# A change to a kernel

A Trainium2 kernel in Tile for eight cores. Each change is traced through the code before it is run; then its result is given, and at the end why.

## The inputs

From the reference program:

~~~python
kernel_name = 'mk_sandwich_d1_jaxref_r8_dc7ed8'
~~~

The reference program's inputs, by name, type and shape, before any split over the cores:

~~~text
L0_attn_x: bfloat16 [16, 256, 128]
L0_attn_Wq: bfloat16 [8, 128, 16]
L0_attn_bq: bfloat16 [8, 16]
L0_attn_Wk: bfloat16 [8, 128, 16]
L0_attn_bk: bfloat16 [8, 16]
L0_attn_Wv: bfloat16 [8, 128, 16]
L0_attn_bv: bfloat16 [8, 16]
L0_attn_Wc2q: bfloat16 [8, 16, 8]
L0_attn_bc2q: bfloat16 [8, 8]
L0_attn_Wo: bfloat16 [128, 128]
L0_attn_bo: bfloat16 [128]
L0_attn_g1: bfloat16 [128]
L0_attn_beta1: bfloat16 [128]
L0_attn_g2: bfloat16 [128]
L0_attn_beta2: bfloat16 [128]
L0_attn_W1: bfloat16 [128, 512]
L0_attn_b1: bfloat16 [512]
L0_attn_Wm: bfloat16 [512, 8]
L0_attn_bm: bfloat16 [8]
L0_attn_Wqo: bfloat16 [8, 512]
L0_attn_bqo: bfloat16 [512]
L0_attn_W2: bfloat16 [512, 128]
L0_attn_b2: bfloat16 [128]
L0_ffn_gate_w: bfloat16 [128, 8]
L0_ffn_w1: bfloat16 [8, 128, 512]
L0_ffn_b1: bfloat16 [8, 512]
L0_ffn_w2: bfloat16 [8, 512, 128]
L0_ffn_b2: bfloat16 [8, 128]
~~~

## The kernel

This version passes the check below. Parts that the changes do not touch are left out, as marked.

~~~python
import random
from contextlib import ExitStack
from concourse import mybir, bass
from concourse.libnrt import PhysicalAddress, get_dma_mask_from_physical, logical_to_physical_core_id
AF = mybir.ActivationFunctionType
ALU = mybir.AluOpType
AX = mybir.AxisListType
BF = mybir.dt.bfloat16
F32 = mybir.dt.float32
F16 = mybir.dt.float16
U32 = mybir.dt.uint32
ENG = mybir.EngineType
LN_EPS = 1e-5
BIG = -30000.0
PI = 3.141592653589793
MAGIC = 12582912.0
MAXBIG = 4
CAP = 80
DUMP = True
RS = 128.0 ** -0.5
class Lazy:
    def __init__(self, pt, path=()):
        self.pt, self.path = pt, path
    def __getitem__(self, k):
        return Lazy(self.pt, self.path + (("__getitem__", (k,), {}),))
    def rearrange(self, *a, **k):
        return Lazy(self.pt, self.path + (("rearrange", a, k),))
    def on(self, ap):
        for name, a, k in self.path:
            ap = getattr(ap, name)(*a, **k)
        return ap
class PT:
    def __init__(self, kind, shape, dt):
        self.kind, self.shape, self.dt = kind, shape, dt
        self.n, self.atomic = 0, True
    def __getitem__(self, k):
        return Lazy(self)[k]
    def view(self, tile):
        n = 1
        for d in self.shape[1:]:
            n *= d
        ap = tile[0:self.shape[0]]
# ... lines 43 to 50 left out
def span(ap):
    sz = 2 if ap.dtype in (BF, F16) else 4
    dims = [list(d) for d in ap.ap]
    ps = dims[0][0] or 1
    lo = ap.offset % ps if dims[0][1] > 1 else ap.offset
    hi = lo + sum(d[0] * (d[1] - 1) for d in dims[1:]) + 1
    return lo * sz, hi * sz
class Op:
    __slots__ = ("eng", "meth", "a", "k", "reads", "writes", "dur", "lat", "preds", "succs", "npred", "ready", "prio", "pts", "ph", "table", "i", "boost", "calls", "grp", "tmin", "alts", "cols", "label")
class Sched:
    def __init__(self, nc, tiles):
        self.nc, self.tiles = nc, tiles
        self.ops, self.hist = [], {}
# ... lines 64 to 66 left out
        self.ph = 0
        self.boost = 0.0
# ... lines 69 to 75 left out
    def proxy(self, eng):
        return Proxy(self, eng)
# ... lines 78 to 83 left out
        op.ph = k.pop("ph", None)
        op.table = None
        op.boost = self.boost
# ... lines 87 to 163 left out
            alts = [("V", "tensor_scalar", (), dict(out=k["out"], in0=k["in_"], scalar1=k["scale"], scalar2=None, op0=ALU.mult)),
                    ("A", "activation", (), dict(kk, func=AF.Copy, scale=k["scale"]))]
        else:
            kk = {"out": k["out"], "in_": k["in_"]}
            alts = [("V", "tensor_copy", (), kk), ("A", "copy", (), kk)]
            if not ps:
                alts.append(("G", "tensor_copy", (), kk))
# ... lines 171 to 189 left out
    def cost(self, op, o, i, items):
        def n(ap):
            r = 1
            for d in ap.shape[1:]:
                r *= d
            return r
        ps = any(isinstance(v, Lazy) for _, v in items)
        N = max([n(x) for x in (o, i) if x is not None] or [1])
        if op.eng == "V":
# ... lines 199 to 203 left out
            if op.meth == "tensor_reduce":
                N = n(i)
# ... lines 206 to 372 left out
    def flush(self, n=400):
# ... lines 374 to 377 left out
        def attempt(par, lab, jit):
            nonlocal best, err
            try:
                p = self.plan(par, lab, jit)
            except RuntimeError as ex:
                err = ex
                return
            if best is None or p[0] <= best[0][0]:
                best = (p, par, lab, jit)
# ... lines 387 to 416 left out
        for o in order:
# ... lines 418 to 420 left out
            if o.eng == "T":
                for _ in range(junk.get(id(o), 0)):
                    self.nc.tensor.matmul(self.junk[0], lhsT=self.junk[1], rhs=self.junk[2][:, 0:256], start=True, stop=True)
            def res(v):
                return v.on(v.pt.view(self.tiles[v.pt.kind][slot[v.pt]])) if isinstance(v, Lazy) else v
            eng = {"V": self.nc.vector, "A": self.nc.scalar, "G": self.nc.gpsimd, "T": self.nc.tensor, "S": self.nc.sync}[o.eng]
# ... lines 427 to 459 left out
class Proxy:
    def __init__(self, sched, eng):
        self._s, self._e = sched, eng
    def __getattr__(self, meth):
        def call(*a, **k):
            self._s.record(self._e, meth, a, k)
        return call
def input_shard_spec():
    return {"L0_attn_x": (("core_a", "core_b", "hbm"), None, None)}
def kernel(tc, ins, outs):
    nc = tc.nc
    I = {k.replace("L0_attn_", "a_").replace("L0_ffn_", "f_"): v[tuple(slice(None) for _ in v.shape)] for k, v in ins.items()}
    out = outs[0][:, :, :]
    with tc.sbuf_pool(name="c", bufs=1) as cp, tc.sbuf_pool(name="w", bufs=2) as wp, \
# ... lines 474 to 476 left out
        def ct(shape, dt, name):
            return cp.tile(shape, dt, name=name)
        tiles = {"sm": [psm.tile([128, 512], F32, name="sm%d" % i)[:] for i in range(7)]}
        jp = psm.tile([128, 512], F32, name="junk")
        sc = Sched(nc, tiles)
        V, A, G, T, SY, X = (sc.proxy(e) for e in "VAGTSX")
        cnt = [0]
        jw = cp.tile([128, 512], BF, name="jw")
        nc.gpsimd.memset(jw[:], 0.0)
        sc.junk = (jp[:, 0:256], jw[:, 0:128], jw[:])
# ... lines 487 to 489 left out
        def wt(shape, dt, name):
            cnt[0] += 1
            return cp.tile(shape, dt, name="%s_%d" % (name, cnt[0]))
        def sm(shape, dt=F32):
            return PT("sm", shape, dt)
        full = sm
        nbig = [0]
        def big():
            p = PT("sm", [128, 512], F32)
            nbig[0] += 1
            p.n = nbig[0]
            return p
        LNEXP, SILU, GELU = "natural_log_exp_and_others", "silu_and_others", "gelu_and_others"
        SETS = {AF.Ln: (LNEXP,), AF.Exp: (LNEXP,), AF.Sin: (SILU,), AF.Tanh: (SILU, GELU), AF.Gelu: (GELU,)}
        def act(out, in_, func, ph=None, **kw):
            if func in SETS:
                assert ph is not None
                A.activation(out=out, in_=in_, func=func, ph=ph, **kw)
                sc.ops[-1].table = SETS[func]
            else:
                A.activation(out=out, in_=in_, func=func, **kw)
# ... lines 511 to 518 left out
        X.memset(out=rb[:], value=0.0)
        X.memset(out=rbc[:], value=0.0)
# ... lines 521 to 537 left out
        X.memset(out=rows[:], value=0.0)
        G.dma_start(out=rows[0:1, 0:128], in_=I["a_beta2"].unsqueeze(0))
        G.dma_start(out=rows[0:1, 128:256], in_=I["a_bo"].unsqueeze(0))
        G.dma_start(out=rows[0:1, 256:264], in_=I["a_bm"].unsqueeze(0))
        bcs = ct([128, 2, 4], BF, "bcs")
        G.dma_start(out=bcs[:, 0], in_=I["a_b1"].rearrange("(p k) -> p k", k=4))
        G.dma_start(out=bcs[:, 1], in_=I["a_bqo"].rearrange("(p k) -> p k", k=4))
# ... lines 545 to 554 left out
        b1r = ct([128, 128], BF, "b1r")
        b2r = ct([128, 1024], BF, "b2r")
        w1 = ct([128, 8, 512], BF, "w1")
        w2 = ct([128, 8, 4, 128], BF, "w2")
        X.memset(out=b1r[:], value=0.0)
        X.memset(out=b2r[:], value=0.0)
# ... lines 561 to 566 left out
        idf = ct([128, 128], F32, "idf")
        G.memset(idf[:], 1.0)
        G.affine_select(out=idf[:], in_=idf[:], compare_op=ALU.is_equal, fill=0.0, base=0, pattern=[[-1, 128]], channel_multiplier=1)
        ones = ct([128, 256], BF, "ones")
        X.memset(out=ones[:], value=1.0)
        mones = ct([128, 128], BF, "mones")
        X.memset(out=mones[:], value=-1.0)
# ... lines 574 to 577 left out
        mhalf = ct([128, 2], F32, "mhalf")
        V.memset(mhalf[:], -0.5)
        qkn = ct([128, 2, 2, 16, 32], BF, "qkn")
        wqp = ct([128, 2, 8, 32], BF, "wqp")
        rbp = ct([128, 2, 8, 32], BF, "rbp")
        X.memset(out=wqp[:], value=0.0)
        X.memset(out=rbp[:], value=0.0)
        X.memset(out=qkn[:, 0], value=0.0)
        X.memset(out=qkn[:, 1], value=0.0)
        idb = ct([128, 128], BF, "idb")
        V.tensor_copy(out=idb[:], in_=idf[:])
        msk = ct([128, 8], F32, "msk")
        V.tensor_reduce(out=msk[:], in_=idf[:].rearrange("p (n d) -> p n d", d=16), axis=AX.X, op=ALU.add)
        V1 = ct([128, 2, 2, 8, 17], BF, "V1")
        V.memset(V1[:, :, :, :, 16:17], 1.0)
        iot = ct([128, 8], F32, "iot")
        G.iota(iot[:], pattern=[[1, 8]], base=0, channel_multiplier=0, allow_small_or_imprecise_dtypes=True)
        io16 = ct([128, 8 * CAP], F16, "io16")
        G.iota(io16[:], pattern=[[1, 8 * CAP]], base=0, channel_multiplier=0, allow_small_or_imprecise_dtypes=True)
        slot = ct([128, 8], F32, "slot")
        G.iota(slot[:], pattern=[[CAP, 8]], base=0, channel_multiplier=1, allow_small_or_imprecise_dtypes=True)
        ecap = ct([128, 2, 8], BF, "ecap")
        for t in range(2):
            G.iota(ecap[:, t], pattern=[[CAP, 8]], base=0, channel_multiplier=0, allow_small_or_imprecise_dtypes=True)
        upp = ct([128, 128], BF, "upp")
        G.affine_select(out=upp[:], in_=ones[:, 0:128], compare_op=ALU.is_gt, fill=0.0, base=0, pattern=[[1, 128]], channel_multiplier=-1)
        n10 = ct([128, 1], F32, "n10")
        V.tensor_scalar(out=n10[:], in0=idf[:, 10:11], scalar1=-1.0, scalar2=1.0, op0=ALU.mult, op1=ALU.add)
        CC = ct([128, 264], F32, "CC")
        G.tensor_scalar(out=CC[:, 0:128], in0=idf[:], scalar1=-1.0 / 128, scalar2=None, op0=ALU.add)
        K = {}
        flag = ct([1, 1], mybir.dt.int32, "flag")
        V.memset(flag[:], 0)
        def fold1():
            bd = ct([128, 8, 8], BF, "bd")
            V.tensor_tensor(out=bd[:], in0=wc[:].unsqueeze(1).to_broadcast([128, 8, 8]),
                            in1=msk[:].unsqueeze(2).to_broadcast([128, 8, 8]), op=ALU.mult)
            bdf = bd[:].rearrange("p n q -> p (n q)")
            pT = sm([128, 2, 128], BF)
            T.transpose(out=pT[:, 0], in_=wqd[:].rearrange("p n d -> p (n d)"), identity=idb[:])
            T.transpose(out=pT[:, 1], in_=wkd[:].rearrange("p n d -> p (n d)"), identity=idb[:])
            wT = ct([128, 2, 128], BF, "wT")
            X.copy(out=wT[:], in_=pT[:])
            yield 0.8
            pc = sm([128, 2])
            for j in range(2):
                T.matmul(pc[:, j:j + 1], lhsT=rb[:, j].rearrange("p n d -> p (n d)"), rhs=ones[:, 0:1], start=True, stop=True)
            bcol = ct([128, 2], BF, "bcol")
            X.copy(out=bcol[:], in_=pc[:])
            pw = sm([128, 2, 64])
            for j in range(2):
                T.matmul(pw[:, j], lhsT=wT[:, j], rhs=bdf, start=True, stop=True)
            wqk = ct([128, 128], BF, "wqk")
            X.copy(out=wqk[:], in_=pw[:].rearrange("p a b -> p (a b)"))
            yield 0.6
            pr = sm([1, 2, 64])
            for j in range(2):
                T.matmul(pr[:, j], lhsT=bcol[:, j:j + 1], rhs=bdf, start=True, stop=False)
                T.matmul(pr[:, j], lhsT=ones[:, 0:1], rhs=rbc[:], start=False, stop=True)
            rqk = ct([128, 128], BF, "rqk")
            X.memset(out=rqk[:], value=0.0)
            V.tensor_copy(out=rqk[0:1, :], in_=pr[:].rearrange("p a b -> p (a b)"))
            K["wqk"], K["rqk"] = wqk, rqk
            X.copy(out=wqp[:, 0, :, 0:16], in_=wqd[:])
            X.copy(out=wqp[:, 1, :, 0:16], in_=wkd[:])
            X.copy(out=rbp[0:1, :, :, 0:16], in_=rb[0:1])
        nc.scalar.preload_act_table_set(LNEXP)
        sc.table = LNEXP
# ... lines 646 to 648 left out
        st = [dict() for _ in range(2)]
        res = ct([128, 2, 2, 128], BF, "res")
        gat = [ct([128, 8, 256], BF, "gat%d" % s) for s in range(2)]
        coll = []
        def enter():
            coll.append(late.enter_context(tc.collective(replica_groups=[list(range(8))], shared_outs=[g_[:] for g_ in gat], sems=2)))
        def phys_of(arm, rank):
            return logical_to_physical_core_id(arm.logical - arm.logical % 8 + rank, arm.node_id_4)
        def send(s):
            cc = coll[0]
            for arm in tc.SwitchCoreId([ENG.Pool]):
                rank = arm.logical % 8
                me = arm.pa.phys
                if rank == 0:
                    cc.wait_entry_barrier(synchronizes=[gat[s][:]])
                    n = sum(bin(get_dma_mask_from_physical(phys_of(arm, r), me)).count("1") for r in range(1, 8))
                    cc.wait_inc(cc.sems[s], n, acquire=[gat[s][:]])
                else:
                    root = phys_of(arm, 0)
                    pa = PhysicalAddress.from_phys(root, node_id=arm.pa.node_id)
                    cc.remote_dma(gat[s][:, rank, :], res[:, s].rearrange("p t d -> p (t d)"), remote_sem=cc.sems[s],
                                  pid=pa.pnc, routing_id=pa.rid, dma_engine_mask=get_dma_mask_from_physical(me, root))
            ov = out.rearrange("(r s) (p t) d -> p r s (t d)", s=2, t=2)
            nc.sync.dma_start(out=ov[:, 0, s], in_=res[:, s].rearrange("p t d -> p (t d)"))
            nc.sync.dma_start(out=ov[:, 1:8, s], in_=gat[s][:, 1:8])
        def pow_rstd(ve, name):
            r = wt([128, 2], F32, name)
            G.tensor_scalar(out=r[:], in0=ve, scalar1=LN_EPS, scalar2=None, op0=ALU.add)
            G.tensor_tensor(out=r[:], in0=r[:], in1=mhalf[:], op=ALU.pow)
            return r
        def sumsq(src, name, psum=False):
            v = wt([128, 2], F32, name)
            j0 = wt([128, 128], BF, name + "j0")
            j1 = wt([128, 128], BF, name + "j1")
            if psum:
                act(j0[:], src(0), AF.Square, scale=RS, accum_out=v[:, 0:1])
            else:
                V.scalar_tensor_tensor(out=j0[:], in0=src(0), scalar=1.0 / 128, in1=src(0), op0=ALU.mult, op1=ALU.mult, accum_out=v[:, 0:1])
            act(j1[:], src(1), AF.Square, scale=RS, accum_out=v[:, 1:2])
            return v
        def stage_a(s):
            S = st[s]
# ... lines 691 to 702 left out
            for t in range(2):
                V.tensor_scalar(out=xb[:, t], in0=x[:, s, t], scalar1=mv[:, t, 0:1], scalar2=r[:, t:t + 1],
                                op0=ALU.subtract, op1=ALU.mult)
            xc = ct([128, 2, 128], F32, "xc%d" % s)
            xn = ct([128, 2, 128], F32, "xn%d" % s)
            for t in range(2):
                G.tensor_scalar(out=xc[:, t], in0=x[:, s, t], scalar1=mv[:, t, 0:1], scalar2=None, op0=ALU.subtract)
            for t in range(2):
                G.tensor_scalar(out=xn[:, t], in0=xc[:, t], scalar1=r[:, t:t + 1], scalar2=None, op0=ALU.mult)
            S["xn"], S["xc"], S["mu0"] = xn, xc, mv
            pt = sm([128, 2, 128], BF)
            for t in range(2):
                T.transpose(out=pt[:, t], in_=xb[:, t], identity=idb[:])
            yield 0.6
            xT = ct([128, 256], BF, "xT%d" % s)
            X.copy(out=xT[:], in_=pt[:].rearrange("p a b -> p (a b)"))
            S["xT"] = xT
            yield 0.3
            pq = sm([128, 2, 128])
            for t in range(2):
                T.matmul(pq[:, t], lhsT=xT[:, 128 * t:128 * t + 128], rhs=K["wqk"][:], start=True, stop=False)
                T.matmul(pq[:, t], lhsT=ones[:, 0:128], rhs=K["rqk"][:], start=False, stop=True)
            sq = wt([128, 256], F32, "sq")
            act(sq[:], pq[:].rearrange("p a b -> p (a b)"), AF.Square)
            yield 0.6
            ssq = ct([128, 32], F32, "ssq%d" % s)
            V.tensor_reduce(out=ssq[:], in_=sq[:].rearrange("p (g q) -> p g q", q=8), axis=AX.X, op=ALU.add)
            S["ssq"] = ssq
            lr = wt([128, 32], F32, "lr")
            rn = wt([128, 32], F32, "rn")
            act(lr[:], ssq[:], AF.Ln, ph=0)
            act(rn[:], lr[:], AF.Exp, ph=0, scale=-0.5)
            yield 1.0
            V.tensor_tensor(out=qkn[:, s, :, :, 0:8],
                            in0=pq[:].rearrange("p t (g q) -> p t g q", q=8),
                            in1=rn[:].rearrange("p (t g) -> p t g", t=2).unsqueeze(3).to_broadcast([128, 2, 16, 8]),
                            op=ALU.mult)
            QK = ct([128, 2, 2, 256], BF, "QK%d" % s)
            for j in range(2):
                for g in range(2):
                    pp = sm([128, 256])
                    T.matmul(pp[:], lhsT=wqp[:, j, 4 * g:4 * g + 4].rearrange("p n d -> p (n d)"), rhs=xT[:],
                             start=True, stop=False)
                    T.matmul(pp[:], lhsT=rbp[:, j, 4 * g:4 * g + 4].rearrange("p n d -> p (n d)"),
                             rhs=ones[:], start=False, stop=True)
                    X.scale(out=QK[:, j, g], in_=pp[:], scale=(1.0, 2.5)[j == 0])
            yield 0.5
            pn = sm([128, 4, 2, 128], BF)
            for c in (0, 2, 1, 3):
                for t in range(2):
                    T.transpose(out=pn[:, c, t], in_=qkn[:, s, t, 4 * c:4 * c + 4].rearrange("p g q -> p (g q)"), identity=idb[:])
            nT = ct([128, 4, 256], BF, "nT%d" % s)
            X.copy(out=nT[:, 0:4:2], in_=pn[:, 0:4:2].rearrange("p c t k -> p c (t k)"))
            X.copy(out=nT[:, 1:4:2], in_=pn[:, 1:4:2].rearrange("p c t k -> p c (t k)"))
            S["nT"] = nT
            yield 0.7
            S["QK"] = QK
            pv = sm([128, 2, 128])
            for t in range(2):
                T.matmul(pv[:, t], lhsT=xT[:, 128 * t:128 * t + 128], rhs=wvd[:].rearrange("p n d -> p (n d)"),
                         start=True, stop=True)
            X.copy(out=V1[:, s, :, :, 0:16], in_=pv[:].rearrange("p t (n d) -> p t n d", d=16))
        def stage_b(s):
            S = st[s]
# ... lines 767 to 786 left out
        def stage_c(s):
            S = st[s]
            QK, qw = S["QK"], S["qw"]
            P = ct([128, 8, 512], BF, "P%d" % s)
            S["P"] = P
            for hp in range(4):
                pcs = [big(), big()]
                sc.grp += 1
                for hh in range(2):
                    T.matmul(pcs[hh][:], lhsT=idb[:], rhs=qw[:, 2 * hp + hh], start=True, stop=False)
                for t in range(2):
                    for hh in range(2):
                        h = 2 * hp + hh
                        g, i = h // 4, h % 4
                        T.matmul(pcs[hh][:, 256 * t:256 * t + 256],
                                 lhsT=QK[32 * i:32 * i + 16, 1, g, 128 * t:128 * t + 128],
                                 rhs=QK[32 * i:32 * i + 16, 0, g, :], start=False, stop=(t == 1))
                sc.grp += 1
                for hh in range(2):
                    act(P[:, 2 * hp + hh], pcs[hh][:], AF.Exp, ph=2 + 2 * s, scale=0.05)
                yield 1.1
        def stage_d(s):
            S = st[s]
            P = S["P"]
            py = full([128, 2, 128])
            py.atomic = False
            po = sm([128, 2, 8, 17])
            for h in range(8):
                for u in range(2):
                    for t in range(2):
                        T.matmul(po[:, u, h], lhsT=P[:, h, 256 * t + 128 * u:256 * t + 128 * u + 128],
                                 rhs=V1[:, s, t, h], start=(t == 0), stop=(t == 1))
            yield 0.8
            rd = wt([128, 2, 8], F32, "rd")
            V.reciprocal(out=rd[:], in_=po[:, :, :, 16])
            at = wt([128, 2, 8, 16], BF, "at")
            V.tensor_tensor(out=at[:], in0=po[:, :, :, 0:16], in1=rd[:].unsqueeze(3).to_broadcast([128, 2, 8, 16]), op=ALU.mult)
            yield 0.8
            pt = sm([128, 2, 128], BF)
            for u in range(2):
                T.transpose(out=pt[:, u], in_=at[:, u].rearrange("p n d -> p (n d)"), identity=idb[:])
            aT = wt([128, 2, 128], BF, "aT")
            X.copy(out=aT[:], in_=pt[:])
            yield 0.6
            T.matmul(py[:].rearrange("p a b -> p (a b)"), lhsT=idf[:], rhs=S["xnb"][:].rearrange("p a b -> p (a b)"), start=True, stop=False)
            for u in range(2):
                T.matmul(py[:, u], lhsT=aT[:, u], rhs=K["woc"][:], start=False, stop=(u == 1))
            pyT = sm([128, 256])
            T.matmul(pyT[:], lhsT=K["woc"][:], rhs=aT[:].rearrange("p u d -> p (u d)"), start=True, stop=True)
            yT = wt([128, 256], F32, "yT")
            V.tensor_tensor(out=yT[:], in0=pyT[:], in1=S["xnbT"][:], op=ALU.add)
            S["py"], S["yT"] = py, yT
            yield 0.3
        def stage_e(s):
            S = st[s]
            py = S["py"]
            ve1 = wt([128, 2], F32, "ve1")
            r1 = wt([128, 2], F32, "r1")
            G.tensor_scalar(out=ve1[:], in0=sumsq(lambda t: py[:, t], "v1", True)[:], scalar1=LN_EPS, scalar2=None, op0=ALU.add)
            G.tensor_tensor(out=r1[:], in0=ve1[:], in1=mhalf[:], op=ALU.pow)
            yT = S["yT"]
            pm = sm([128, 2, 24])
            for t in range(2):
                T.matmul(pm[:, t], lhsT=yT[:, 128 * t:128 * t + 128], rhs=K["w1m"][:], start=True, stop=True)
            pz = sm([128, 2, 256])
            pz.atomic = False
            yTb = wt([128, 256], BF, "yTb")
            X.copy(out=yTb[:], in_=yT[:])
            for t in range(2):
                T.matmul(pz[:, t, 128:256], lhsT=yT[:, 128 * t:128 * t + 128], rhs=K["CCg"][:], start=(t == 0), stop=False)
# ... lines 857 to 862 left out
                V.scalar_tensor_tensor(out=qm[:, t], in0=pm[:, t, 0:16], scalar=r1[:, t:t + 1], in1=K["bmb"][:], op0=ALU.mult, op1=ALU.add)
# ... lines 864 to 886 left out
        def stage_f(s):
            S = st[s]
# ... lines 889 to 923 left out
                V.scalar_tensor_tensor(out=oo[:, t], in0=pz[:, t, 128:256], scalar=r2[:, t:t + 1], in1=K["be2c"][:], op0=ALU.mult, op1=ALU.add)
            lg = wt([128, 2, 8], F32, "lg")
            for t in range(2):
                V.scalar_tensor_tensor(out=lg[:, t], in0=lgz[:, t], scalar=r2[:, t:t + 1], in1=K["beg"][:], op0=ALU.mult, op1=ALU.add)
            for t in range(2):
                V.scalar_tensor_tensor(out=lg[:, t], in0=lg[:, t], scalar=r3[:, t:t + 1], in1=S["xcg"][:, t], op0=ALU.mult, op1=ALU.add)
            yield 1.7
            xd = ct([128, 2, 128], F32, "xd%d" % s)
            for t in range(2):
                V.scalar_tensor_tensor(out=xd[:, t], in0=oo[:, t], scalar=r3[:, t:t + 1], in1=S["xc"][:, t], op0=ALU.mult, op1=ALU.add)
            r4 = pow_rstd(sumsq(lambda t: xd[:, t], "v4")[:], "r4")
            xdb = wt([128, 2, 128], BF, "xdb")
            G.tensor_copy(out=xdb[:], in_=xd[:])
            x2 = ct([128, 2, 128], F32, "x2%d" % s)
            for t in range(2):
                G.tensor_scalar(out=x2[:, t], in0=xd[:, t], scalar1=S["mu0"][:, t, 0:1], scalar2=None, op0=ALU.add)
            S["x2"] = x2
            mx = wt([128, 2, 8], F32, "mx")
            ix = wt([128, 2, 8], U32, "ix")
            for t in range(2):
                V.max(out=mx[:, t], in_=lg[:, t])
            for t in range(2):
                V.max_index(out=ix[:, t], in_max=mx[:, t], in_values=lg[:, t])
            ohb = wt([128, 2, 8], BF, "ohb")
            V.tensor_tensor(out=ohb[:], in0=iot[:].unsqueeze(1).to_broadcast([128, 2, 8]), in1=ix[:, :, 0:1].to_broadcast([128, 2, 8]), op=ALU.is_equal)
            S["lg"], S["mx"], S["r4"], S["xdb"], S["ohb"] = lg, mx, r4, xdb, ohb
            yield 1.0
        def stage_x(s):
            S = st[s]
            ohb, xdb = S["ohb"], S["xdb"]
            pp = sm([128, 2, 8])
            T.matmul(pp[:].rearrange("p a b -> p (a b)"), lhsT=idb[:], rhs=ecap[:].rearrange("p a b -> p (a b)"), start=True, stop=False)
            T.matmul(pp[:].rearrange("p a b -> p (a b)"), lhsT=upp[:], rhs=ohb[:].rearrange("p a b -> p (a b)"), start=False, stop=False)
            T.matmul(pp[:, 1], lhsT=ones[:, 0:128], rhs=ohb[:, 0], start=False, stop=True)
            gs = wt([128, 2], F32, "gs")
            gj = wt([128, 2, 8], F32, "gj")
            for t in range(2):
                V.scalar_tensor_tensor(out=gj[:, t], in0=pp[:, t], scalar=1.0, in1=ohb[:, t], op0=ALU.mult, op1=ALU.mult, accum_out=gs[:, t:t + 1])
            Pd = wt([128, 2, 8 * CAP], BF, "Pd")
            for t in range(2):
                V.tensor_scalar(out=Pd[:, t], in0=io16[:], scalar1=gs[:, t:t + 1], scalar2=S["r4"][:, t:t + 1], op0=ALU.is_equal, op1=ALU.mult)
            XT = ct([128, 8 * CAP], BF, "XT%d" % s)
            px = [sm([128, 4 * CAP]), sm([128, 4 * CAP])]
            for h in range(2):
                for t in range(2):
                    T.matmul(px[h][:], lhsT=xdb[:, t], rhs=Pd[:, t, 4 * CAP * h:4 * CAP * h + 4 * CAP], start=(t == 0), stop=(t == 1))
                X.copy(out=XT[:, 4 * CAP * h:4 * CAP * h + 4 * CAP], in_=px[h][:])
            S["XT"] = XT
            pg = sm([128, 2, 128])
            for t in range(2):
                T.matmul(pg[:, t], lhsT=gs[:, t:t + 1].to_broadcast([128, 128]), rhs=idf[:], start=True, stop=True)
            gb = wt([128, 256], F16, "gb")
            X.copy(out=gb[:], in_=pg[:].rearrange("p a b -> p (a b)"))
            PTm = ct([128, 8, 256], BF, "PTm%d" % s)
            for e in range(8):
                V.tensor_scalar(out=PTm[:, e], in0=gb[:], scalar1=slot[:, e:e + 1], scalar2=None, op0=ALU.is_equal)
            S["PTm"] = PTm
            yield 1
        def stage_g(s):
            S = st[s]
            XT, PTm = S["XT"], S["PTm"]
            per = 512 // CAP
            hT = ct([128, 32, CAP], BF, "hT%d" % s)
            for b0 in range(0, 32, per):
                nb = min(per, 32 - b0)
                ph = big()
                T.matmul(ph[:, 0:nb * CAP].rearrange("p (j c) -> p j c", j=nb), lhsT=b1r[:], rhs=idb[:, b0:b0 + nb].unsqueeze(2).to_broadcast([128, nb, CAP]), start=True, stop=False)
                for j in range(nb):
                    e, k = (b0 + j) // 4, (b0 + j) % 4
                    T.matmul(ph[:, j * CAP:j * CAP + CAP], lhsT=w1[:, e, 128 * k:128 * k + 128], rhs=XT[:, CAP * e:CAP * e + CAP], start=False, stop=(j == nb - 1))
                act(hT[:, b0:b0 + nb].rearrange("p j c -> p (j c)"), ph[:, 0:nb * CAP], AF.Gelu, ph=6)
            ye = ct([128, 8, 128], BF, "ye%d" % s)
            for h in range(2):
                py = sm([CAP, 4, 128])
                T.matmul(py[:].rearrange("p a b -> p (a b)"), lhsT=idb[:, 0:1].to_broadcast([128, CAP]), rhs=b2r[:, 512 * h:512 * h + 512], start=True, stop=False)
                for e in range(4 * h, 4 * h + 4):
                    for k in range(4):
                        T.matmul(py[:, e % 4], lhsT=hT[:, 4 * e + k], rhs=w2[:, e, k], start=False, stop=(e % 4 == 3 and k == 3))
                for e2 in range(2):
                    X.copy(out=ye[0:CAP, 4 * h + 2 * e2:4 * h + 2 * e2 + 2], in_=py[:, 2 * e2:2 * e2 + 2])
            hsc = wt([128, 2], F32, "hsc")
            G.tensor_scalar(out=hsc[:], in0=S["r4"][:], scalar1=0.5, scalar2=None, op0=ALU.mult)
            dl = wt([128, 2, 8], F32, "dl")
            G.tensor_tensor(out=dl[:], in0=S["lg"][:], in1=S["mx"][:, :, 0:1].to_broadcast([128, 2, 8]), op=ALU.subtract)
            G.tensor_tensor(out=dl[:], in0=dl[:], in1=hsc[:].unsqueeze(2).to_broadcast([128, 2, 8]), op=ALU.mult)
            th = wt([128, 2, 8], F32, "th")
            act(th[:], dl[:], AF.Tanh, ph=6)
            G.tensor_scalar(out=th[:], in0=th[:], scalar1=-1.0, scalar2=1.0, op0=ALU.mult, op1=ALU.add)
            V.reciprocal(out=th[:], in_=th[:])
            sS = wt([128, 2], F32, "sS")
            V.tensor_reduce(out=sS[:], in_=th[:], axis=AX.X, op=ALU.add)
            G.tensor_scalar(out=sS[:], in0=sS[:], scalar1=2.0, scalar2=-8.0, op0=ALU.mult, op1=ALU.add)
            s2 = wt([128, 2], F32, "s2")
            G.tensor_tensor(out=s2[:], in0=sS[:], in1=sS[:], op=ALU.mult)
            G.tensor_scalar(out=s2[:], in0=s2[:], scalar1=LN_EPS, scalar2=None, op0=ALU.mult)
            s6 = wt([128, 2, 6], F32, "l5s6")
            mv = wt([128, 2, 2], F32, "l5mv")
            r5 = wt([128, 2], F32, "r5")
            u5 = wt([128, 2, 128], F32, "u5")
            for t in range(2):
                yy = sm([128, 128])
                for e in range(8):
                    T.matmul(yy[:], lhsT=PTm[0:CAP, e, 128 * t:128 * t + 128], rhs=ye[0:CAP, e], start=(e == 0), stop=(e == 7))
                V.bn_stats(out=s6[:, t], in_=yy[:])
                V.bn_aggr(out=mv[:, t], in_=s6[:, t])
                G.tensor_tensor(out=r5[:, t:t + 1], in0=mv[:, t, 1:2], in1=s2[:, t:t + 1], op=ALU.add)
                G.tensor_tensor(out=r5[:, t:t + 1], in0=r5[:, t:t + 1], in1=mhalf[:, 0:1], op=ALU.pow)
                V.tensor_scalar(out=u5[:, t], in0=yy[:], scalar1=mv[:, t, 0:1], scalar2=None, op0=ALU.subtract)
                yield 1.0
                V.scalar_tensor_tensor(out=res[:, s, t], in0=u5[:, t], scalar=r5[:, t:t + 1], in1=S["x2"][:, t], op0=ALU.mult, op1=ALU.add)
        def fold2():
            tm, sc.tmin = sc.tmin, 24.0
            for s in range(2):
                X.memset(out=gat[s][:], value=0.0)
            G.call(fn=enter, out=gat[1][:], in_=gat[0][:])
            sc.tmin = tm
            ws = ct([128, 1], F32, "ws")
            V.tensor_reduce(out=ws[:], in_=wo[:], axis=AX.X, op=ALU.add)
            wos = ct([128, 1], F32, "wos")
            G.tensor_scalar(out=wos[:], in0=ws[:], scalar1=1.0 / 128, scalar2=None, op0=ALU.mult)
            woc = ct([128, 128], BF, "woc")
            G.tensor_scalar(out=woc[:], in0=wo[:], scalar1=wos[:, 0:1], scalar2=None, op0=ALU.subtract)
            K["woc"] = woc
            yield 0.5
            gwf = ct([128, 8], F32, "gwf")
            G.tensor_copy(out=gwf[:], in_=gw[:])
            pb2 = sm([128, 2, 128])
            T.matmul(pb2[:, 0], lhsT=ones[:, 0:128], rhs=rows[:, 0:128], start=True, stop=True)
            T.matmul(pb2[:, 1], lhsT=ones[:, 0:128], rhs=rows[:, 128:256], start=True, stop=True)
            r2m = ct([128, 2], F32, "r2m")
            V.tensor_reduce(out=r2m[:], in_=pb2[:], axis=AX.X, op=ALU.add)
            G.tensor_scalar(out=r2m[:], in0=r2m[:], scalar1=1.0 / 128, scalar2=None, op0=ALU.mult)
            bvb = ct([128, 128], BF, "bvb")
            G.tensor_copy(out=bvb[:], in_=cols[:, 4:5].to_broadcast([128, 128]))
            yield 0.7
            pbv = sm([128, 128])
            T.matmul(pbv[:], lhsT=bvb[:], rhs=woc[:], start=True, stop=True)
            be2c = ct([128, 128], F32, "be2c")
            V.tensor_scalar(out=be2c[:], in0=pb2[:, 0], scalar1=r2m[:, 0:1], scalar2=None, op0=ALU.subtract)
            bob = ct([128, 128], F32, "bob")
            V.tensor_scalar(out=bob[:], in0=pb2[:, 1], scalar1=r2m[:, 1:2], scalar2=None, op0=ALU.subtract)
# ... lines 1065 to 1098 left out
                    V.scalar_tensor_tensor(out=xcg[:, t], in0=gws[:], scalar=st[s]["mu0"][:, t, 0:1], in1=pxg[:, t], op0=ALU.mult, op1=ALU.add)
# ... lines 1100 to 1143 left out
            V.tensor_copy(out=CC[:, 256:264], in_=pcw[:])
            CCg = ct([128, 128], F32, "CCg")
            G.tensor_scalar(out=CCg[:], in0=CC[:, 128:256], scalar1=cf[:, 0:1], scalar2=None, op0=ALU.mult)
            Cgb = ct([128, 128], BF, "Cgb")
            G.tensor_scalar(out=Cgb[:], in0=CC[:, 0:128], scalar1=cf[:, 0:1], scalar2=None, op0=ALU.mult)
            K["Cgb"] = Cgb
            K["CCg"] = CCg
            V.tensor_scalar(out=w1mg[:, 16:24], in0=pcw[:], scalar1=cf[:, 0:1], scalar2=None, op0=ALU.mult)
            pbm = sm([128, 8])
            T.matmul(pbm[:], lhsT=cf[:, 2:3].to_broadcast([128, 128]), rhs=w1m[:], start=True, stop=False)
            for k in range(4):
                T.matmul(pbm[:], lhsT=bcs[:, 0, k:k + 1].to_broadcast([128, 128]), rhs=Wm[:, k], start=False, stop=False)
            T.matmul(pbm[:], lhsT=ones[:, 0:128], rhs=rows[:, 256:264], start=False, stop=True)
            bmb = ct([128, 16], F32, "bmb")
            V.tensor_copy(out=bmb[:, 0:8], in_=pbm[:])
            V.tensor_scalar(out=bmb[:, 8:16], in0=pbm[:], scalar1=0.125, scalar2=0.25, op0=ALU.mult, op1=ALU.add)
            K["bmb"] = bmb
            yield 0.8
            pwz = sm([11, 264])
            T.matmul(pwz[:], lhsT=wq2T[:], rhs=CC[:], start=True, stop=True)
            wq2 = ct([128, 264], BF, "wq2")
            wlo = ct([128, 264], F32, "wlo")
            X.memset(out=wq2[:], value=0.0)
            V.tensor_copy(out=wq2[0:11], in_=pwz[:])
            V.tensor_tensor(out=wlo[0:11], in0=pwz[:], in1=wq2[0:11], op=ALU.subtract)
            V.tensor_scalar(out=wlo[0:11], in0=wlo[0:11], scalar1=idf[0:11, 10:11], scalar2=None, op0=ALU.mult)
            V.scalar_tensor_tensor(out=wq2[0:11], in0=wq2[0:11], scalar=n10[0:11], in1=wlo[0:11], op0=ALU.mult, op1=ALU.add)
            K["wq2"] = wq2
        def do(g, boost=0.0):
            sc.boost = boost
            sc.label += 1
            for _ in g:
                pass
        do(fold1(), 2.5)
        do(stage_a(0), 3.0)
        do(stage_b(0), 3.0)
        do(stage_a(1), 0.0)
        sc.tmin = 8.0
        do(fold2(), -1.0)
        sc.tmin = 0.0
        do(stage_c(0), 3.0)
        do(stage_b(1), 2.0)
        do(stage_d(0), 2.0)
        do(stage_e(0), 2.0)
        do(stage_c(1), 2.0)
        do(stage_f(0), 1.0)
        do(stage_d(1), 2.0)
        do(stage_e(1), 2.0)
        do(stage_x(0), 0.5)
        do(stage_f(1), 1.0)
        do(stage_g(0), 0.0)
        do(stage_x(1), 1.0)
        do(stage_g(1), 1.0)
        sc.flush()
        v = nc.values_load(flag[0:1, 0:1])
        with tc.If(v > 0):
            nc.vector.memset(res[:], 0.0)
            nc.scalar.copy(out=jw[:, 0:2], in_=jw[:, 2:4])
            nc.tensor.matmul(jp[:, 0:256], lhsT=jw[:, 0:128], rhs=jw[:, 0:256], start=True, stop=True)
            nc.gpsimd.memset(jw[:, 0:2], 0.0)
        send(0)
        send(1)
~~~

## The check

Each version is built for the chip and then run in the instruction-level simulator with its race detector on. The run must end, and the outputs must be finite and agree with the reference within bounds. A version can fail by a data race, a semaphore race, a deadlock, NaN or inf, wrong values, a read of memory that it has not written, or a refusal by the build. The simulator fills memory that was never written with NaN and refuses most reads of bytes that still belong to an earlier tile. Tile gives a tile its slot at its first write; tiles of one tag take their slots in the order in which the code first writes them, while other ready work may be reordered; a deadlock over slots is found when the kernel is built.

## Change 1, to the kernel above

~~~diff
--- before.py
+++ after.py
@@ -9,6 +9,7 @@
 F32 = mybir.dt.float32
 F16 = mybir.dt.float16
 U32 = mybir.dt.uint32
+I32 = mybir.dt.int32
 ENG = mybir.EngineType
 LN_EPS = 1e-5
 BIG = -30000.0
@@ -605,9 +606,16 @@
         V.tensor_scalar(out=n10[:], in0=idf[:, 10:11], scalar1=-1.0, scalar2=1.0, op0=ALU.mult, op1=ALU.add)
         CC = ct([128, 264], F32, "CC")
         G.tensor_scalar(out=CC[:, 0:128], in0=idf[:], scalar1=-1.0 / 128, scalar2=None, op0=ALU.add)
+        lim = ct([128, 48], F32, "lim")
+        G.memset(lim[:, 0:32], 1e4)
+        G.memset(lim[:, 32:48], 1e20)
+        flim = ct([1, 9], F32, "flim")
+        G.memset(flim[:, 0:8], CAP + 0.5)
+        G.memset(flim[:, 8:9], 0.5 - 48 * 128)
+        flag = [ct([1, 1], F32, "flag%d" % s) for s in range(2)]
+        unsafe = {}
+        GUARDED = [ENG.PE, ENG.Activation, ENG.DVE, ENG.Pool]
         K = {}
-        flag = ct([1, 1], mybir.dt.int32, "flag")
-        V.memset(flag[:], 0)
         def fold1():
             bd = ct([128, 8, 8], BF, "bd")
             V.tensor_tensor(out=bd[:], in0=wc[:].unsqueeze(1).to_broadcast([128, 8, 8]),
@@ -729,13 +737,15 @@
             V.tensor_reduce(out=ssq[:], in_=sq[:].rearrange("p (g q) -> p g q", q=8), axis=AX.X, op=ALU.add)
             S["ssq"] = ssq
             lr = wt([128, 32], F32, "lr")
-            rn = wt([128, 32], F32, "rn")
+            chk = ct([128, 48], F32, "chk%d" % s)
+            S["chk"] = chk
+            rn = chk[:, 0:32]
             act(lr[:], ssq[:], AF.Ln, ph=0)
-            act(rn[:], lr[:], AF.Exp, ph=0, scale=-0.5)
+            act(rn, lr[:], AF.Exp, ph=0, scale=-0.5)
             yield 1.0
             V.tensor_tensor(out=qkn[:, s, :, :, 0:8],
                             in0=pq[:].rearrange("p t (g q) -> p t g q", q=8),
-                            in1=rn[:].rearrange("p (t g) -> p t g", t=2).unsqueeze(3).to_broadcast([128, 2, 16, 8]),
+                            in1=rn.rearrange("p (t g) -> p t g", t=2).unsqueeze(3).to_broadcast([128, 2, 16, 8]),
                             op=ALU.mult)
             QK = ct([128, 2, 2, 256], BF, "QK%d" % s)
             for j in range(2):
@@ -817,11 +827,20 @@
                         T.matmul(po[:, u, h], lhsT=P[:, h, 256 * t + 128 * u:256 * t + 128 * u + 128],
                                  rhs=V1[:, s, t, h], start=(t == 0), stop=(t == 1))
             yield 0.8
-            rd = wt([128, 2, 8], F32, "rd")
-            V.reciprocal(out=rd[:], in_=po[:, :, :, 16])
+            rd = S["chk"][:, 32:48].rearrange("p (u h) -> p u h", u=2)
+            V.reciprocal(out=rd, in_=po[:, :, :, 16])
             at = wt([128, 2, 8, 16], BF, "at")
-            V.tensor_tensor(out=at[:], in0=po[:, :, :, 0:16], in1=rd[:].unsqueeze(3).to_broadcast([128, 2, 8, 16]), op=ALU.mult)
+            V.tensor_tensor(out=at[:], in0=po[:, :, :, 0:16], in1=rd.unsqueeze(3).to_broadcast([128, 2, 8, 16]), op=ALU.mult)
             yield 0.8
+            bt, sc.boost = sc.boost, -2.0
+            cl = wt([128, 48], F32, "cl")
+            ok = wt([128, 1], F32, "ok")
+            okb = ct([128, 1], BF, "okb%d" % s)
+            G.tensor_tensor(out=cl[:], in0=S["chk"][:], in1=lim[:], op=ALU.min)
+            V.scalar_tensor_tensor(out=wt([128, 48], F32, "okj")[:], in0=cl[:], scalar=1e-20, in1=S["chk"][:], op0=ALU.max, op1=ALU.is_equal, accum_out=ok[:])
+            G.tensor_copy(out=okb[:], in_=ok[:])
+            S["okb"] = okb
+            sc.boost = bt
             pt = sm([128, 2, 128], BF)
             for u in range(2):
                 T.transpose(out=pt[:, u], in_=at[:, u].rearrange("p n d -> p (n d)"), identity=idb[:])
@@ -955,6 +974,14 @@
             T.matmul(pp[:].rearrange("p a b -> p (a b)"), lhsT=idb[:], rhs=ecap[:].rearrange("p a b -> p (a b)"), start=True, stop=False)
             T.matmul(pp[:].rearrange("p a b -> p (a b)"), lhsT=upp[:], rhs=ohb[:].rearrange("p a b -> p (a b)"), start=False, stop=False)
             T.matmul(pp[:, 1], lhsT=ones[:, 0:128], rhs=ohb[:, 0], start=False, stop=True)
+            bt, sc.boost = sc.boost, -2.0
+            pfl = sm([1, 9])
+            for t in range(2):
+                T.matmul(pfl[:, 0:8], lhsT=ones[:, 0:1], rhs=ohb[:, t], start=(t == 0), stop=(t == 1))
+            T.matmul(pfl[:, 8:9], lhsT=mones[:, 0:1], rhs=S["okb"][:], start=True, stop=True)
+            V.scalar_tensor_tensor(out=wt([1, 9], F32, "flj")[:], in0=pfl[:], scalar=1.0, in1=flim[:], op0=ALU.mult, op1=ALU.is_gt, accum_out=flag[s][:])
+            G.call(fn=lambda: unsafe.__setitem__(s, nc.values_load(flag[s][0:1, 0:1].bitcast(I32), engines=GUARDED)), out=flag[s][:], in_=flag[s][:])
+            sc.boost = bt
             gs = wt([128, 2], F32, "gs")
             gj = wt([128, 2, 8], F32, "gj")
             for t in range(2):
@@ -1031,6 +1058,7 @@
                 V.tensor_scalar(out=u5[:, t], in0=yy[:], scalar1=mv[:, t, 0:1], scalar2=None, op0=ALU.subtract)
                 yield 1.0
                 V.scalar_tensor_tensor(out=res[:, s, t], in0=u5[:, t], scalar=r5[:, t:t + 1], in1=S["x2"][:, t], op0=ALU.mult, op1=ALU.add)
+            G.call(fn=lambda: (guard(s), send(s)), out=gat[s][:], in_=res[:, s])
         def fold2():
             tm, sc.tmin = sc.tmin, 24.0
             for s in range(2):
@@ -1169,6 +1197,140 @@
             V.tensor_scalar(out=wlo[0:11], in0=wlo[0:11], scalar1=idf[0:11, 10:11], scalar2=None, op0=ALU.mult)
             V.scalar_tensor_tensor(out=wq2[0:11], in0=wq2[0:11], scalar=n10[0:11], in1=wlo[0:11], op0=ALU.mult, op1=ALU.add)
             K["wq2"] = wq2
+        fb = {}
+        def ft(shape, dt, name):
+            if name not in fb:
+                fb[name] = cp.tile(shape, dt, name="fb_" + name)
+            return fb[name]
+        def guard(s):
+            tiles = [ft(*a) for a in FB]
+            with tc.If(unsafe[s] > 0):
+                redo(s, *[t[:] for t in tiles])
+                nc.scalar.preload_act_table_set(GELU)
+        FB = [([128, 32], F32, "half"), ([128, 32], F32, "nrm"), ([128, 4, 256], BF, "rT"), ([128, 256], F32, "den"),
+              ([128, 256], F32, "fid"), ([128, 256], F32, "sn"), ([128, 256], F32, "aw"), ([128, 4], F32, "c4"),
+              ([128, 256], BF, "Pr"), ([128, 256], BF, "PrT"), ([128, 2, 128], BF, "at"), ([128, 256], BF, "aT"),
+              ([128, 2, 128], F32, "y"), ([128, 256], F32, "yT"), ([128, 256], BF, "yTb"), ([128, 24], F32, "qm"),
+              ([128, 8], F32, "rr"), ([128, 16], BF, "qe"), ([128, 128], BF, "qT"), ([128, 128], F32, "oo"),
+              ([128, 2, 8], F32, "lg"), ([128, 2, 8], F32, "mx"), ([128, 8], U32, "ix"), ([128, 2, 8], F32, "oh"),
+              ([128, 2, 128], F32, "xd"), ([128, 2], F32, "r4"), ([128, 2, 128], BF, "xs"), ([128, 256], BF, "xsT"),
+              ([128, 4, 256], BF, "hT"), ([128, 2, 128], F32, "acc"), ([128, 6], F32, "s6"), ([128, 128], F32, "sq")]
+        def redo(s, half, nrm, rT, den, fid, sn, aw, c4, Pr, PrT, at, aT, y, yT, yTb, qm, rr, qe, qT, oo, lg, mx, ix, oh, xd, r4, xs, xsT, hT, acc, s6, sq):
+            S = st[s]
+            ve, ac, pe, gp = nc.vector, nc.scalar, nc.tensor, nc.gpsimd
+            P = jp[:]
+            Pb = P.bitcast(BF)
+            def rstd(dst, src):
+                ve.scalar_tensor_tensor(out=sq, in0=src, scalar=1.0 / 128, in1=src, op0=ALU.mult, op1=ALU.mult, accum_out=dst)
+                gp.tensor_scalar(out=dst, in0=dst, scalar1=LN_EPS, scalar2=None, op0=ALU.add)
+                gp.tensor_tensor(out=dst, in0=dst, in1=mhalf[:, 0:1], op=ALU.pow)
+            for t in range(2):
+                pe.matmul(P[:, 128 * t:128 * t + 128], lhsT=S["xT"][:, 128 * t:128 * t + 128], rhs=K["wqk"][:], start=True, stop=False)
+                pe.matmul(P[:, 128 * t:128 * t + 128], lhsT=ones[:, 0:128], rhs=K["rqk"][:], start=False, stop=True)
+            ve.tensor_copy(out=qkn[:, s, :, :, 0:8], in_=P[:, 0:256].rearrange("p (t g q) -> p t g q", t=2, q=8))
+            gp.memset(half, 0.5)
+            gp.tensor_tensor(out=nrm, in0=S["ssq"][:], in1=half, op=ALU.pow)
+            for c in range(4):
+                for t in range(2):
+                    pe.transpose(out=Pb[:, 256 * c + 128 * t:256 * c + 128 * t + 128], in_=qkn[:, s, t, 4 * c:4 * c + 4].rearrange("p g q -> p (g q)"), identity=idb[:])
+            ve.tensor_copy(out=rT, in_=Pb.rearrange("p (c k) -> p c k", c=4))
+            QK = S["QK"]
+            for t in range(2):
+                for h in range(8):
+                    g, i = h // 4, h % 4
+                    pe.matmul(P[:, 0:256], lhsT=rT[32 * i:32 * i + 8, g, 128 * t:128 * t + 128], rhs=rT[32 * i:32 * i + 8, 2 + g, :], start=True, stop=True)
+                    ve.tensor_copy(out=fid, in_=P[:, 0:256])
+                    for u in range(2):
+                        pe.matmul(P[:, 128 * u:128 * u + 128], lhsT=nrm[:, 16 * u + 8 + h:16 * u + 9 + h].to_broadcast([128, 128]), rhs=idf[:], start=True, stop=True)
+                    ve.tensor_scalar(out=den, in0=P[:, 0:256], scalar1=nrm[:, 16 * t + h:16 * t + h + 1], scalar2=1e-8, op0=ALU.mult, op1=ALU.max)
+                    ve.reciprocal(out=den, in_=den)
+                    ve.tensor_tensor(out=fid, in0=fid, in1=den, op=ALU.mult)
+                    ac.activation(out=sn, in_=fid, func=AF.Sin, scale=PI)
+                    ve.scalar_tensor_tensor(out=aw, in0=sn, scalar=10.0, in1=fid, op0=ALU.add, op1=ALU.mult)
+                    pe.matmul(P[:, 0:256], lhsT=QK[32 * i:32 * i + 16, 0, g, 128 * t:128 * t + 128], rhs=QK[32 * i:32 * i + 16, 1, g, :], start=True, stop=True)
+                    ve.tensor_tensor(out=aw, in0=P[:, 0:256], in1=aw, op=ALU.add)
+                    ve.tensor_reduce(out=c4[:, 0:1], in_=aw, axis=AX.X, op=ALU.max)
+                    ve.tensor_scalar(out=c4[:, 0:1], in0=c4[:, 0:1], scalar1=-0.05, scalar2=None, op0=ALU.mult)
+                    ac.activation(out=Pr, in_=aw, func=AF.Exp, scale=0.05, bias=c4[:, 0:1])
+                    for u in range(2):
+                        pe.transpose(out=Pb[:, 128 * u:128 * u + 128], in_=Pr[:, 128 * u:128 * u + 128], identity=idb[:])
+                    ve.tensor_copy(out=PrT, in_=Pb[:, 0:256])
+                    for u in range(2):
+                        pe.matmul(P[:, 0:17], lhsT=PrT[:, 128 * u:128 * u + 128], rhs=V1[:, s, u, h], start=(u == 0), stop=(u == 1))
+                    ve.reciprocal(out=c4[:, 1:2], in_=P[:, 16:17])
+                    ve.tensor_scalar(out=at[:, t, 16 * h:16 * h + 16], in0=P[:, 0:16], scalar1=c4[:, 1:2], scalar2=None, op0=ALU.mult)
+            for t in range(2):
+                pe.transpose(out=Pb[:, 128 * t:128 * t + 128], in_=at[:, t], identity=idb[:])
+            ve.tensor_copy(out=aT, in_=Pb[:, 0:256])
+            for t in range(2):
+                pe.matmul(P[:, 128 * t:128 * t + 128], lhsT=aT[:, 128 * t:128 * t + 128], rhs=K["woc"][:], start=True, stop=True)
+            ve.tensor_tensor(out=y, in0=P[:, 0:256].rearrange("p (t d) -> p t d", t=2), in1=S["xnb"][:], op=ALU.add)
+            for t in range(2):
+                rstd(c4[:, t:t + 1], y[:, t])
+                ve.tensor_scalar(out=y[:, t], in0=y[:, t], scalar1=c4[:, t:t + 1], scalar2=None, op0=ALU.mult)
+            for t in range(2):
+                pe.transpose(out=P[:, 128 * t:128 * t + 128], in_=y[:, t], identity=idf[:])
+            ve.tensor_copy(out=yT, in_=P[:, 0:256])
+            ve.tensor_copy(out=yTb, in_=yT)
+            for t in range(2):
+                yt, ytb = yT[:, 128 * t:128 * t + 128], yTb[:, 128 * t:128 * t + 128]
+                pe.matmul(P[:, 0:24], lhsT=yt, rhs=K["w1m"][:], start=True, stop=True)
+                ve.tensor_tensor(out=qm[:, 0:16], in0=P[:, 0:16], in1=K["bmb"][:], op=ALU.add)
+                ve.tensor_copy(out=qm[:, 16:24], in_=P[:, 16:24])
+                ve.tensor_scalar(out=rr, in0=qm[:, 8:16], scalar1=MAGIC, scalar2=MAGIC, op0=ALU.add, op1=ALU.subtract)
+                ve.tensor_tensor(out=rr, in0=qm[:, 8:16], in1=rr, op=ALU.subtract)
+                ac.activation(out=rr, in_=rr, func=AF.Sin, scale=2 * PI)
+                ac.activation(out=qm[:, 0:8], in_=qm[:, 0:8], func=AF.Tanh)
+                gp.memset(qe, 0.0)
+                ve.tensor_tensor(out=qe[:, 0:8], in0=qm[:, 0:8], in1=rr, op=ALU.mult)
+                ve.memset(qe[:, 8:11:2], 1.0)
+                pe.transpose(out=Pb[0:16, 0:128], in_=qe, identity=idb[:])
+                ve.tensor_copy(out=qT[0:16], in_=Pb[0:16, 0:128])
+                wq = K["wq2"]
+                pe.matmul(P[:, 0:128], lhsT=ytb, rhs=K["Cgb"][:], start=True, stop=False)
+                pe.matmul(P[:, 0:128], lhsT=qT[0:16], rhs=wq[0:16, 0:128], start=False, stop=True)
+                pe.matmul(P[:, 128:256], lhsT=yt, rhs=K["CCg"][:], start=True, stop=False)
+                pe.matmul(P[:, 128:256], lhsT=qT[0:16], rhs=wq[0:16, 128:256], start=False, stop=True)
+                pe.matmul(P[:, 256:264], lhsT=qT[0:16], rhs=wq[0:16, 256:264], start=True, stop=True)
+                ve.tensor_tensor(out=qm[:, 16:24], in0=P[:, 256:264], in1=qm[:, 16:24], op=ALU.add)
+                ve.tensor_copy(out=oo, in_=P[:, 0:128])
+                rstd(c4[:, 0:1], oo)
+                ve.scalar_tensor_tensor(out=oo, in0=P[:, 128:256], scalar=c4[:, 0:1], in1=K["be2c"][:], op0=ALU.mult, op1=ALU.add)
+                rstd(c4[:, 1:2], oo)
+                ve.scalar_tensor_tensor(out=qm[:, 16:24], in0=qm[:, 16:24], scalar=c4[:, 0:1], in1=K["beg"][:], op0=ALU.mult, op1=ALU.add)
+                ve.scalar_tensor_tensor(out=lg[:, t], in0=qm[:, 16:24], scalar=c4[:, 1:2], in1=S["xcg"][:, t], op0=ALU.mult, op1=ALU.add)
+                ve.scalar_tensor_tensor(out=xd[:, t], in0=oo, scalar=c4[:, 1:2], in1=S["xc"][:, t], op0=ALU.mult, op1=ALU.add)
+                rstd(r4[:, t:t + 1], xd[:, t])
+                ve.tensor_scalar(out=xs[:, t], in0=xd[:, t], scalar1=r4[:, t:t + 1], scalar2=None, op0=ALU.mult)
+                ve.max(out=mx[:, t], in_=lg[:, t])
+                ve.max_index(out=ix, in_max=mx[:, t], in_values=lg[:, t])
+                ve.tensor_tensor(out=oh[:, t], in0=iot[:], in1=ix[:, 0:1].to_broadcast([128, 8]), op=ALU.is_equal)
+            for t in range(2):
+                pe.transpose(out=Pb[:, 128 * t:128 * t + 128], in_=xs[:, t], identity=idb[:])
+            ve.tensor_copy(out=xsT, in_=Pb[:, 0:256])
+            gp.memset(acc, 0.0)
+            for e in range(8):
+                for k in range(4):
+                    pe.matmul(P[:, 0:256], lhsT=b1r[:], rhs=idb[:, 4 * e + k:4 * e + k + 1].to_broadcast([128, 256]), start=True, stop=False)
+                    pe.matmul(P[:, 0:256], lhsT=w1[:, e, 128 * k:128 * k + 128], rhs=xsT, start=False, stop=True)
+                    ac.activation(out=hT[:, k], in_=P[:, 0:256], func=AF.Gelu)
+                for t in range(2):
+                    pe.matmul(P[:, 0:128], lhsT=idb[:, 0:1].to_broadcast([128, 128]), rhs=b2r[:, 128 * e:128 * e + 128], start=True, stop=False)
+                    for k in range(4):
+                        pe.matmul(P[:, 0:128], lhsT=hT[:, k, 128 * t:128 * t + 128], rhs=w2[:, e, k], start=False, stop=(k == 3))
+                    ve.scalar_tensor_tensor(out=acc[:, t], in0=P[:, 0:128], scalar=oh[:, t, e:e + 1], in1=acc[:, t], op0=ALU.mult, op1=ALU.add)
+            for t in range(2):
+                gp.tensor_tensor(out=lg[:, t], in0=lg[:, t], in1=mx[:, t, 0:1].to_broadcast([128, 8]), op=ALU.subtract)
+                ac.activation(out=rr, in_=lg[:, t], func=AF.Exp, scale=r4[:, t:t + 1], accum_out=c4[:, 0:1])
+                gp.tensor_tensor(out=c4[:, 1:2], in0=c4[:, 0:1], in1=c4[:, 0:1], op=ALU.mult)
+                gp.tensor_scalar(out=c4[:, 1:2], in0=c4[:, 1:2], scalar1=LN_EPS, scalar2=None, op0=ALU.mult)
+                ve.bn_stats(out=s6, in_=acc[:, t])
+                ve.bn_aggr(out=c4[:, 2:4], in_=s6)
+                gp.tensor_tensor(out=c4[:, 3:4], in0=c4[:, 3:4], in1=c4[:, 1:2], op=ALU.add)
+                gp.tensor_tensor(out=c4[:, 3:4], in0=c4[:, 3:4], in1=mhalf[:, 0:1], op=ALU.pow)
+                ve.tensor_scalar(out=acc[:, t], in0=acc[:, t], scalar1=c4[:, 2:3], scalar2=None, op0=ALU.subtract)
+                ve.tensor_scalar(out=xd[:, t], in0=xd[:, t], scalar1=S["mu0"][:, t, 0:1], scalar2=None, op0=ALU.add)
+                ve.scalar_tensor_tensor(out=res[:, s, t], in0=acc[:, t], scalar=c4[:, 3:4], in1=xd[:, t], op0=ALU.mult, op1=ALU.add)
         def do(g, boost=0.0):
             sc.boost = boost
             sc.label += 1
@@ -1195,11 +1357,3 @@
         do(stage_x(1), 1.0)
         do(stage_g(1), 1.0)
         sc.flush()
-        v = nc.values_load(flag[0:1, 0:1])
-        with tc.If(v > 0):
-            nc.vector.memset(res[:], 0.0)
-            nc.scalar.copy(out=jw[:, 0:2], in_=jw[:, 2:4])
-            nc.tensor.matmul(jp[:, 0:256], lhsT=jw[:, 0:128], rhs=jw[:, 0:256], start=True, stop=True)
-            nc.gpsimd.memset(jw[:, 0:2], 0.0)
-        send(0)
-        send(1)
~~~

### Trace

1. Hunks in order.
 - `I32` is added.
 - `lim` [128,48], `flim` [1,9], two F32 `flag` tiles, `unsafe` and `GUARDED` (four engines) replace the int32 zero flag.
 - stage_a: `rn` becomes `chk[:, 0:32]` of a per-s tile.
 - stage_d: `rd` becomes `chk[:, 32:48]`; clamp, compare and count go into `ok` and `okb`.
 - stage_x: PSUM view `pfl` [1,9], three matmuls, one VectorE compare into `flag[s]`, and a call that loads registers.
 - stage_g: a call that emits `guard(s)` and `send(s)`.
 - New `ft`, `guard`, `FB` and `redo`, which use the `jp` bank and about 30 SBUF tiles.
 - The tail loses the old load, its If and both sends.

2. Flag arithmetic. `okj` compares the clamped value with the value; `ok` is 48 on a partition where all pass. 48 is exact in bf16. `mones` gives -48·128 = -6144 in `pfl[8]`; the limit is `0.5 - 48 * 128` = -6143.5. -6144 > -6143.5 is false, so the count is 0. One bad entry gives -6143, which is true. Counts up to 80 are not above 80.5; 81 is. The sum is 0.0 or at least 1.0, and its bits read as int32 are 0 or positive, so `unsafe[s] > 0` works.
 Does `accum_out` add when op1 is `is_equal`? The passing `sumsq` uses the same instruction with op1 mult and gets a sum, so the accumulator adds independently of op1. The count holds.

3. `chk` coverage. Columns 0:32 are written by `act(rn, lr[:], AF.Exp...)`, and 32:48 by `V.reciprocal(out=rd...)` with u·8+h from 0 to 15. `cl` reads all 48 afterwards. `lim` is written over 0:32 and 32:48, `flim` over 0:8 and 8:9. No unwritten byte is read. The GpSimd operands here are all SBUF.

4. `pfl` groups. Columns 0:8 get start at t=0 and stop at t=1; column 8 then has its own start. By the Trainium skill's PSUM page a start clears written bits over the bank and quadrant, not data. In recorded order, the second start comes after the first group has finished, so nothing is overwritten. The scheduler's treatment of a PT with `atomic` True lies in lines left out. Stationary [128,1] against [128,8] and [128,1] gives [1,8] and [1,1], as sliced. The VectorE compare has one PSUM input and one SBUF input, which that page permits.

5. Emission order of the calls. `guard(s)` reads `unsafe[s]`, set by the stage_x call. Could the scheduler emit the guard call first and raise a KeyError in the build? The guard call names `gat[s]` and `res[:, s]`; the loading call names `flag[s]`. No printed data edge joins them, and the boost around the load is -2.0. The load becomes ready after one-hot counts and a compare; the guard waits for px, Gelu, both expert products and the stage_g normalisation of the same s. `plan` and `record` are left out, so strict order is not proven. The long chain makes an inversion unlikely.

6. Does everything `redo` reads exist when it is emitted? `res[s]` descends from `xT`, `QK`, `V1`, `ssq`, `xnb`, `xcg`, `xc`, `mu0`, and from `woc`, `w1m`, `bmb`, `Cgb`, `CCg`, `wq2`, `be2c`, `beg`, through stages a to g. `w1`, `w2`, `b1r` and `b2r` feed stage_g itself; `iot`, `mhalf`, `idf` and `idb` are ancestors too. Edges from both t writes of `res[:, s]` reach the call through its `in_`. Some consuming lines are left out, but these names are the fast path's own inputs.

7. `redo` legality. All PSUM is `P` = `jp[:]`, 512 fp32 columns, one bank; `Pb` is 1024 bf16 columns, and c=3, t=1 ends at 256·3+128+128 = 1024. No GpSimd line has `P` as an operand. Each two-tensor VectorE line has at most one PSUM input, for example `in0=P[:, 0:256], in1=aw`; `rstd` gets `y`, `oo` or `xd`, all SBUF. Transposes write bf16 to `Pb` from bf16 and fp32 to `P` from `y`. Head slices start at 32·i, with 96 the last, and 8 or 16 rows long. First head: nrm columns 8 and 24 are the key norms for u=0 and 1; last head: 15 and 31. Groups inside the bank run one after the other.

8. Does the branch cover its engines? `redo` uses vector, scalar, tensor and gpsimd; `GUARDED` lists exactly those. Sync is used in `send`, outside the If. The scratch tiles are created before `with tc.If` and cached, so s=1 reuses the same tiles; each is written before read inside the body. Shared `jp` also receives junk matmuls, but Tile derives the waits from emission order.

9. Activation table. The guard follows stage_g Gelu work with ph=6; after redo's Sin, Exp and Tanh, `preload_act_table_set(GELU)` restores the set that stage_g(1) needs. That also closes the case where the branch is skipped, because both paths leave the same set active.

10. Early send. Call s writes `gat[s]` in the scheduler's view; `enter` reads `gat[0]` and writes `gat[1]`, so both sends come after it and `coll[0]` exists. On rank 0, Pool blocks on `cc.wait_inc(cc.sems[0], ...)` while stage_g(1) may need it. Does a cycle form? Ranks 1 to 7 only send, and their s=0 result needs nothing from rank 0's s=1 work beyond entry. The block ends. `sems[0]` and `sems[1]` stay separate, so no increment can meet the wrong wait. The output DMA reads `gat[s]` after `acquire`, and `res[:, s]` after the last writer.

11. Space. `FB` adds roughly 17 KiB per partition (four 1 KiB F32 rows, two 2 KiB bf16 tiles, smaller ones). The printed large tiles, w1, w2, P, hT, gat, PTm and others, come to around 100 KiB against about 208 KiB usable. The full sum is not formed because lines are left out; no shortage shows.

12. Forecast. With ordinary drawn inputs both flags should be zero and the branch skipped, and the fast path's arithmetic is unchanged. The riskiest new access is `unsafe[s]` at guard emission, closed only by readiness order and not by a named edge; next is the mid-schedule send, closed by the `gat` edge to `enter`. No certain fault was found, so a pass is expected.

Verdict before the run: it passes the check (chance of passing: 75 in 100).

### Result

The version was refused by the build.

~~~text
AssertionError: tensor_tensor on nc.gpsimd: min with in0 dt.float32, in1 dt.float32 and out dt.float32 has no Pool-engine datapath: with a floating-point out the Pool engine runs only pow, or add, subtract and mult on floating-point inputs (neuron-cc: NCC_IBIR766 "the Pool engine only supports pow/add/subtract/mult for float TensorTensor", or NCC_IXCG966 / NCC_IXCG083 when in0 is a 32- or 64-bit integer); use nc.vector.tensor_tensor
~~~

## Trying a fix

The message names an elementwise `min` on `nc.gpsimd` with both inputs and the output in float32. It says that with a floating-point output the Pool engine runs only pow, or add, subtract and mult on floating-point inputs. Proxy `G` stands for `self.nc.gpsimd`, and stage_d's new line computes `cl` from `S["chk"]` and `lim` with `op=ALU.min`; all three tiles are F32 [128, 48]. That line sets off the refusal. Step 3 checked only that the operands lie in SBUF, not the operation. The repair can supply the same upper clamp on an engine whose floating-point `tensor_tensor` has `min`. VectorE is what the message suggests, and it keeps `lim`, the compare and the count unchanged. The other printed GpSimd `tensor_tensor` calls, those in `redo` included, use only pow, add, subtract or mult, so none needs the same change.

~~~diff
--- before.py
+++ after.py
@@ -837,5 +837,5 @@
             ok = wt([128, 1], F32, "ok")
             okb = ct([128, 1], BF, "okb%d" % s)
-            G.tensor_tensor(out=cl[:], in0=S["chk"][:], in1=lim[:], op=ALU.min)
+            V.tensor_tensor(out=cl[:], in0=S["chk"][:], in1=lim[:], op=ALU.min)
             V.scalar_tensor_tensor(out=wt([128, 48], F32, "okj")[:], in0=cl[:], scalar=1e-20, in1=S["chk"][:], op0=ALU.max, op1=ALU.is_equal, accum_out=ok[:])
             G.tensor_copy(out=okb[:], in_=ok[:])
~~~

The only printed `min` on GpSimd moves to VectorE with the same SBUF operands, start partitions and tiles, so the refusal goes and no space is added. The schedule may shift by one VectorE instruction. The refusal may have hidden a later one: the build had not yet shown that `redo`, the register load from `flag[s]`, the order of the two calls and the mid-schedule sends are accepted. Those remain the main risk. Chance of passing: 72 in 100.

The patched version passed the check.

The run confirms that the refusal came from the single `min` line: only that line was patched, and the whole version then passed, though it was not run on a chip. The patch cures the fault for the check. It keeps the clamp, the count and the flag, and gives up only the placement of one operation on the Pool engine. The pass does not show that the body of `redo` computes right values, because no result shows its branch being taken.

## Why change 1 failed

The rule comes from the message: the Pool engine has a limited set of operations for a floating-point `tensor_tensor`, whatever memory the operands lie in. Before the change, every printed Pool `tensor_tensor` call kept to that set, with `ALU.pow`, `ALU.add`, `ALU.subtract` or `ALU.mult`. Tile contents, scheduling and the runtime branch play no part in the refusal.

On a chip. The build refuses this version, so no program exists and nothing reaches a chip.

The trace in hindsight. Step 3 missed the fault. It took up `cl` and closed with "The GpSimd operands here are all SBUF". That tests memory access only and assumes that the Pool engine accepts any elementwise operation. Step 7 likewise asked only whether a GpSimd operand lay in `P`. The printed code gave a cue: `min` stood alone among the printed Pool `tensor_tensor` calls.

Step 10 erred in saying that Pool blocks on `cc.wait_inc`. Called as in `send`, it only declares a count; the later accesses to `gat[s]` named in `acquire=` wait.

Step 11's total of about 17 KiB holds (17,840 bytes), but `FB` has eight 1 KiB F32 tiles, not four. Step 5's ordering risk was left open; the patched version has the same calls and passed, which does not prove every schedule.

To carry over. When a change puts a `tensor_tensor` with floating-point output on the Pool engine, check its operation and input dtypes as well as its memories: by the message only pow, or add, subtract and mult on floating-point inputs, are accepted there, so `min` belongs on VectorE.
